# A change to a kernel

A Trainium2 kernel in raw Bass. Each change is traced through the code before it is run; then its result is given, and at the end why.

## The inputs

From the reference program:

~~~python
kernel_name = 'mk_metaformer_d2_conv_nchw1024_r4_6d2b71'
~~~

The reference program's inputs, by name, type and shape:

~~~text
x: float32 [16, 256, 16, 16]
L0_conv_conv_w: float32 [8, 8]
L0_conv_conv_b: float32 [8]
L0_conv_gn_w: float32 [8]
L0_conv_gn_b: float32 [8]
L0_ffn_gate_w: float32 [8, 256]
L0_ffn_w1: float32 [8, 512, 256]
L0_ffn_w2: float32 [8, 256, 512]
L0_ffn_w3: float32 [8, 512, 256]
L1_conv_weight: float32 [256, 256]
L1_conv_bias: float32 [256, 1]
L1_ffn_gate_w: float32 [256, 8]
L1_ffn_gate_b: float32 [8]
L1_ffn_w1: float32 [8, 256, 1024]
L1_ffn_b1: float32 [8, 1024]
L1_ffn_w2: float32 [8, 1024, 256]
L1_ffn_b2: float32 [8, 256]
~~~

## The kernel

This version passes the check below. Parts that the changes do not touch are left out, as marked.

~~~python
from contextlib import ExitStack
import concourse.bass as bass
from concourse import mybir
ALU = mybir.AluOpType
ACT = mybir.ActivationFunctionType
AX = mybir.AxisListType
F32 = mybir.dt.float32
F16 = mybir.dt.float16
I32 = mybir.dt.int32
U32 = mybir.dt.uint32
P = 128
NB, C, HW = 16, 256, 16
L = HW * HW
KC = C // P
HB = NB // 2
UT = L // P
NT = NB * UT
CG = 8
NG = P // CG
E = 8
FH = (512, 1024)
TILE = 256
TILES = (2 * NB * L + E * TILE) // TILE
GROUPS = TILES * TILE // P
XSCALE = 1024.0
BIG = 2.0 ** 14
def bass_metaformer(nc, x, conv_w, conv_b, gn_w, gn_b, gate0, w1, w2, w3, weight, bias,
                    gate1, gate1_b, v1, b1, v2, b2, out):
    ctx = ExitStack()
    with ctx:
        def sb(name, shape, dt=F32):
            return ctx.enter_context(nc.sbuf_tensor(name, shape, dt))
        def sem(name):
            return ctx.enter_context(nc.semaphore(name))
        def sem2(name):
            return [sem(f"{name}_{j}") for j in range(2)]
        rows_x = [nc.dram_tensor(f"rows_x{f}", (NT * P, 2 * C), F16, kind="Internal").ap() for f in range(2)]
        split_v = nc.dram_tensor("split_v", (E, P, 8 * FH[1]), F16, kind="Internal").ap()
        rows_y = [nc.dram_tensor(f"rows_y{f}", ((2 * NT + 2) * P, C), F32, kind="Internal").ap() for f in range(2)]
        bank = [ctx.enter_context(nc.psum_tensor(f"bank{n}", [P, 512], F32)) for n in range(8)]
# ... lines 41 to 45 left out
        region = sb("region", [P, 8192])
        wreg = sb("wreg", [P, 32768])
        line = region[:, 0:2048].rearrange("p (r k b l) -> p r k b l", r=2, k=KC, b=NB)
        sig = region[:, 2048:4096].rearrange("p (r k b l) -> p r k b l", r=2, k=KC, b=NB)
        rows = region[:, :].bitcast(F16).rearrange("p (t c) -> p t c", t=NT)
        gate_act = region[:, 0:2048].rearrange("p (h n) -> p h n", h=4)
        hid_hi = region[:, 2048:3072].bitcast(F16).rearrange("p (c n) -> p c n", n=TILE)
        hid_lo = region[:, 3072:4096].bitcast(F16).rearrange("p (c n) -> p c n", n=TILE)
        hid = region[:, 5120:6144].rearrange("p (h n) -> p h n", h=2)
        b2_all = region[:, 5632:7680].rearrange("p (e c) -> p e c", e=E)
        x_rows = region[:, 4096:4608].bitcast(F16).rearrange("p (g c) -> p g c", g=2)
        y_rows = region[:, 4608:5120].rearrange("p (g c) -> p g c", g=2)
        g = wreg[:, 0:8192].rearrange("p (k n) -> p k n", k=KC)
        gated = wreg[:, 8192:24576].rearrange("p (r k n) -> p r k n", r=2, k=KC)
        x_in = wreg[:, 16384:24576].rearrange("p (b k n) -> p b k n", b=NB, k=KC)
        w1_s = wreg[:, 0:8192].bitcast(F16).rearrange("p (e k s n) -> p e k s n", e=E, k=KC, s=2)
        w3_s = wreg[:, 8192:16384].bitcast(F16).rearrange("p (e k s n) -> p e k s n", e=E, k=KC, s=2)
        w2_s = wreg[:, 16384:24576].bitcast(F16).rearrange("p (e c s n) -> p e c s n", e=E, c=4, s=2)
        stage0 = wreg[:, 24576:30720].rearrange("p (j m n) -> p j m n", j=2, m=3)
        PIECES = 32
        piece_in = wreg[:, 24576:26624].rearrange("p (j m n) -> p j m n", j=2, m=2)
        piece_out = wreg[:, 26624:28672].bitcast(F16).rearrange("p (j m s n) -> p j m s n", j=2, m=2, s=2)
        sum_in = wreg[:, 30720:32256].rearrange("p (j n) -> p j n", j=3)
        v_s = wreg[:, 0:8192].bitcast(F16).rearrange("p (j q m s n) -> p j q m s n", j=2, q=4, m=2, s=2)
        mix = region[:, 5120:6144].rearrange("p (j r k n) -> p j r k n", j=2, r=2, k=KC)
        sig_mix = region[:, 6144:7168].rearrange("p (j k n) -> p j k n", j=2, k=KC)
        own = iter((region[:, a:b] for a, b in [(7168 + 64 * n, 7232 + 64 * n) for n in range(7)]))
        four = lambda v: v.rearrange("p (r k b) -> p r k b", r=2, k=KC)
        coef, a_gn, b_gn, soft, shift = (four(next(own)) for _ in range(5))
        ends = next(own)[:, 0:KC * NB].rearrange("p (k b) -> p k b", k=KC)
        soft_in = next(own)
        soft_t = region[0:64, 7616:7872].rearrange("p (a n) -> p a n", a=2)
        soft_s = region[0:64, 7872:7904].rearrange("p (a n) -> p a n", a=2)
        in_group = region[:, 7904:8032]
        conv_bd = region[:, 8032:8160]
        xn = sb("xn", [P, 2, UT, C])
        xt = sb("xt", [P, 2, KC, L])
        ident = sb("ident", [P, P])
        ident16 = sb("ident16", [P, P], F16)
        ones16 = sb("ones16", [P, 2], F16)
        small8 = region[0:CG, 8176:8176 + CG + 3]
        repeat8 = region[0:CG, 5120:5120 + P]
# ... lines 88 to 92 left out
        st_gn = xt[:, 0].rearrange("p k n -> p (k n)")[:, 0:384].rearrange("p (n s) -> p n s", s=6)
        x_cols = xt[:].rearrange("p j k n -> p (j k n)").bitcast(F16).rearrange(
            "p (j r s k n) -> p j r s k n", j=2, r=2, s=2, k=KC)
        conv1_nat = xn[:, 0].rearrange("p a c -> p (a c)").rearrange("p (q i) -> p q i", q=KC)
        gate0_nat = xt[0:E, 1].rearrange("p k n -> p (k n)")[:, 0:C]
        b1_nat = xt[0:64, 1].rearrange("p k n -> p (k n)")[:, C:C + P]
        gath0 = [[xn[:, 0], xn[:, 1], xt[:, 0], xt[:, 1]],
                 [wreg[:, 14336 + 512 * n:14848 + 512 * n].rearrange("p (a c) -> p a c", a=2) for n in range(4)]]
        gath1 = [wreg[:, 512 * n:512 * n + 512].rearrange("p (a c) -> p a c", a=2) for n in range(4)]
        quart = [v[:, j, h] for v in (xn, xt) for j in range(2) for h in range(2)]
        ex, hot1, hot2, eq, slot_f, incl, tot = (q.rearrange("p (t e) -> p t e", e=E) for q in quart[1:])
        hots16 = quart[0][:, 0:NT * E // 2].bitcast(F16).rearrange("p (t e) -> p t e", e=E)
        xn_all, xt_all = (v.rearrange("p j a c -> p (j a c)") for v in (xn[:], xt[:]))
        hot_lane = xn_all[:, 0:8 * P // 2].bitcast(F16).rearrange("p (b n) -> p b n", n=P)
        by_choice = lambda v: v.rearrange("p (k t) -> p k t", k=2)
        slot_i, lane_i, group_i = (by_choice(xn_all[:, 512 + 64 * q:576 + 64 * q].bitcast(U32)) for q in range(3))
        lane_f, group_f = (by_choice(xn_all[:, 512 + 64 * q:576 + 64 * q]) for q in range(2))
        id_f = by_choice(xt_all[:, 960:1024])
        hot_group = xt_all[:, 0:8 * GROUPS].bitcast(F16).rearrange("p (b v n) -> p b v n", v=2, n=GROUPS)
        hot_one = xt_all[:, 8 * GROUPS:12 * GROUPS].bitcast(F16).rearrange("p (b n) -> p b n", n=GROUPS)
        pad_f, sum_f, to_f = (xn_all[:, 704 + GROUPS * q:704 + GROUPS * (q + 1)] for q in range(3))
        conv1_wt = sb("conv1_wt", [P, KC, C])
# ... lines 115 to 123 left out
        moves = routed[:, 0:2 * GROUPS + 4].bitcast(U32).rearrange("p (g m) -> p g m", m=2)
        before16 = routed[:, 2 * GROUPS + 4:2 * GROUPS + 4 + P // 2].bitcast(F16)
        bias_rows = routed
        fetch_now, put_now = sb("fetch_now", [P, 2], U32), sb("put_now", [P, 2], U32)
        first_rows = sb("first_rows", [P, 2], U32)
        count16 = sb("count16", [P, P], F16)
        lane = sb("lane", [P, 3])
        b1_t = sb("b1_t", [P, E, 8])
        sum_piece = wreg[:, 32256:32256 + 2 * PIECES].rearrange("p (m q) -> p m q", m=2)
        own1 = iter(wreg[:, 32320 + 24 * n:32344 + 24 * n] for n in range(6))
        by_expert = lambda name: [sb(name, [P, E, 3]), next(own1).rearrange("p (e m) -> p e m", m=3)]
        peak, peak_all, pw, inv, scl = (by_expert(name) for name in ("peak", "peak_all", "pw", "inv", "scl"))
# ... lines 136 to 139 left out
        mean_gn, var_gn, rstd_gn = (wide[:, 256 + 64 * q:320 + 64 * q] for q in range(3))
        step = sem("vector_step")
        consts = sem("consts")
        params = sem("params")
        x_loaded = [sem(f"x_loaded_{q}") for q in range(4)]
        x_turned, x_copied = sem2("x_turned"), sem2("x_copied")
        stats = sem("stats")
        var_ready, sd_ready = sem("var_ready"), sem("sd_ready")
        norm_order = {0: 1, 4: 2, 1: 3, 2: 4, 3: 5}
        xn_ready, xn_turned, xt_ready, xt_used = sem2("xn_ready"), sem2("xn_turned"), sem2("xt_ready"), sem2("xt_used")
        bd_ready, lines_ready, gates_psum, sig_ready = sem("bd_ready"), sem("lines_ready"), sem("gates_psum"), sem("sig_ready")
        signed, pool_mid, gated_by_pool = sem("signed"), sem("pool_mid"), sem("gated_by_pool")
        gated_mid, gn_stats = sem("gated_mid"), sem("gn_stats")
        logit_ready, logit_turned, logit_sub, logit_exp = sem("logit_ready"), sem("logit_turned"), sem("logit_sub"), sem("logit_exp")
        soft_ready, soft_turned, shift_ready, shift_psum = sem("soft_ready"), sem("soft_turned"), sem("shift_ready"), sem("shift_psum")
        mix_ready, mix_psum, mix_sig, mix_out = sem2("mix_ready"), sem2("mix_psum"), sem2("mix_sig"), sem2("mix_out")
        mix_turned, mix_added = sem2("mix_turned"), sem2("mix_added")
        fin_turned, fin_copied, fin_stored = sem2("fin_turned"), sem2("fin_copied"), sem2("fin_stored")
        def pairs(eng, body, first=0):
            body(first)
            with eng.Fori(first + 1, HB) as i:
                body(i)
        def image_rows(v):
            return v.rearrange("p (b h w) -> p b h w", b=NB, h=HW)
        def gate_by_rows(eng, r, k):
            gates = sig[:, r, k, :, 0:HW].unsqueeze(3).to_broadcast([P, NB, HW, HW])
            return eng.tensor_tensor(image_rows(gated[:, r, k, :]), image_rows(g[:, k, :]), gates, ALU.mult)
        def gate_by_columns(eng, r, k):
            gates = sig[:, r, k, :, HW:2 * HW].unsqueeze(2).to_broadcast([P, NB, HW, HW])
            o = image_rows(gated[:, r, k, :])
            return eng.tensor_tensor(o, o, gates, ALU.mult)
        def free(eng, semaphore, count):
            if not isinstance(count, int) or count > 0:
                eng.wait_ge(semaphore, count)
        scratch = wreg[:, 32256:32768]
        nat_loaded, nat_turned, nat_copied, bias_loaded = sem("nat_loaded"), sem("nat_turned"), sem("nat_copied"), sem("bias_loaded")
        small_psum, small_ready = sem("small_psum"), sem("small_ready")
        gates_loaded = sem("gates_loaded")
        two = lambda name: [sem(f"{name}{f}") for f in range(2)]
        rows_hi, rows_ready = sem2("rows_hi"), sem2("rows_ready")
        logits_kept, exp_in, exp_out = sem2("logits_kept"), two("exp_in"), two("exp_out")
        hots_ready, counts_psum, moves_ready, rows_stored = two("hots_ready"), two("counts_psum"), two("moves_ready"), two("rows_stored")
        listed, list_taken = sem("listed"), sem("list_taken")
        fetches_copied, puts_copied = two("fetches_copied"), two("puts_copied")
        ids_listed = sem("ids_listed")
        y_used = [sem(f"y_used_{n}") for n in range(4)]
        y_gathered = [[sem(f"y_gathered_{n}") for n in range(4)], x_loaded]
        y_half = two("y_half")
        peak_ready, peak_spread = sem("peak_ready"), two("peak_spread")
        scan0_loaded = sem2("scan0_loaded")
        piece_loaded, piece_hi, piece_lo, piece_stored = sem("piece_loaded"), sem("piece_hi"), sem("piece_lo"), sem("piece_stored")
        sum_loaded, summed, peak1_ready = [sem(f"sum_loaded{j}") for j in range(3)], sem("summed"), sem("peak1_ready")
        v_loaded = sem2("v_loaded")
        stage_loaded = sem2("stage_loaded")
        w_scale, w_turned, w_hi, w_lo = two("w_scale"), sem("w_turned"), sem("w_hi"), sem("w_lo")
        before_again = sem("before_again")
        fac_ready = two("fac_ready")
        xr_loaded, xc_ready = ([two(f"{name}{r}_") for r in range(2)] for name in ("xr_loaded", "xc_ready"))
        z_ready, silu_done, hid_ready, hi_ready, lo_ready = two("z_ready"), two("silu_done"), sem("hid_ready"), two("hi_ready"), two("lo_ready")
        y_ready, y_copied, y_free = two("y_ready"), two("y_copied"), two("y_free")
        bias_added, conv_added = sem2("bias_added"), sem2("conv_added")
        block = ctx.enter_context(nc.Block())
        @block.sync
        def _(sp):
            for q in range(4):
                sp.dma_start(x_in[:, 4 * q:4 * q + 4].rearrange("p b k n -> p (b k) n"),
                             x[4 * q:4 * q + 4].rearrange("b (k p) l -> p (b k) l", p=P)).then_inc(x_loaded[q], 16)
            sp.dma_start(conv1_nat, weight.rearrange("(q p) i -> p q i", p=P)).then_inc(nat_loaded, 16)
            sp.dma_start(gate0_nat, gate0).then_inc(nat_loaded, 16)
            sp.dma_start(b1_nat, b1.rearrange("e (c n) -> (e c) n", n=P)).then_inc(nat_loaded, 16)
            sp.dma_start(small8[:, 0:CG], conv_w.rearrange("o i -> i o"), allow_slow_non_contiguous=True).then_inc(params, 16)
            for c, v in enumerate((conv_b, gn_w, gn_b)):
                sp.dma_start(small8[:, CG + c:CG + c + 1], v.rearrange("(c a) -> c a", a=1)).then_inc(params, 16)
            sp.dma_start(gate_w[:, 1], gate1.rearrange("(k p) e -> p k e", p=P)).then_inc(gates_loaded, 16)
            def load_stage0(e, j, loaded):
                for m, w in enumerate((w1, w3)):
                    sp.dma_start(stage0[:, j, m].rearrange("p (c d) -> p c d", c=4),
                                 w[bass.ds(e, 1)].rearrange("a (c p) d -> p (a c) d", p=P)).then_inc(loaded[j], 16)
                sp.dma_start(stage0[:, j, 2].rearrange("p (c h) -> p c h", c=KC),
                             w2[bass.ds(e, 1)].rearrange("a (c p) h -> p (a c) h", p=P)).then_inc(loaded[j], 16)
            v1_rows, v2_rows = v1.rearrange("e (k p) f -> (e k) p f", p=P), v2.rearrange("e (q c p) d -> (e q) p c d", c=2, p=P)
            def load_half(to, m, n):
                if m == 0:
                    return sp.dma_start(to, v1_rows[bass.ds(n // 2, 1), :, bass.ds(n % 2 * 512, 512)].rearrange("a p f -> p (a f)"))
                return sp.dma_start(to.rearrange("p (c d) -> p c d", c=2), v2_rows[bass.ds(n, 1)].rearrange("a p c d -> p (a c) d"))
            def store_rows(f, i):
                for j in range(2):
                    sp.wait_ge(rows_ready[j], HB * f + i + 1)
                sp.dma_start(rows_x[f][bass.ds(i * 4 * P, 4 * P)].rearrange("(t p) c -> p t c", p=P),
                             rows[:, bass.ds(4 * i, 4), :]).then_inc(rows_stored[f], 16)
            def load_outputs(f, i, side=0):
                by_token = rows_y[f][0:2 * NT * P].rearrange("(k t p) c -> p k t c", k=2, p=P)
                for q in range(4):
                    free(sp, y_used[q], HB * f + i - (1 - f))
                    sp.dma_start((gath0[side], gath1)[f][q],
                                 by_token[:, :, bass.ds(4 * i + q, 1), :].rearrange("p k t c -> p (k t) c")
                                 ).then_inc(y_gathered[side][q], 16)
            for j in range(2):
                load_stage0(j, j, scan0_loaded)
            for n in range(2 * PIECES):
                free(sp, summed, n - 2)
                load_half(sum_in[:, n % 3], n % 2, n // 2).then_inc(sum_loaded[n % 3], 16)
            with sp.Fori(0, HB // 2 - 1) as h:
                for j in range(2):
                    store_rows(0, 2 * h + j)
                    sp.wait_ge(peak_ready, 2 * h + j + 1)
                    load_stage0(2 * h + j + 2, j, scan0_loaded)
            for j in range(2):
                store_rows(0, HB - 2 + j)
                sp.wait_ge(peak_ready, E - 1 + j)
                load_stage0(j, j, stage_loaded)
            with sp.Fori(1, E // 2) as i:
                for j in range(2):
                    sp.wait_ge(w_turned, 6 * (2 * i + j - 1))
                    load_stage0(2 * i + j, j, stage_loaded)
            def turn_rows(f, n):
                for r in range(2):
                    sp.wait_ge(xr_loaded[r][f], 16 * (n + 1))
                    to = x_cols[:, bass.ds(n % 2, 1), r].rearrange("p j s k n -> p (j s k) n")
                    sp.dma_start_transpose(to, x_rows[:, r]).then_inc(xc_ready[r][f], 16)
            def load_piece(n):
                slot, piece = (n, n) if isinstance(n, int) else (n % 2, n % PIECES)
                for m in range(2):
                    load_half(piece_in[:, bass.ds(slot, 1), m].rearrange("p j n -> p (j n)"), m, piece).then_inc(piece_loaded, 16)
            def store_piece(n):
                sp.dma_start(split_v[bass.ds(n % PIECES // 4, 1), :, bass.ds(n % 4 * (2 * FH[1]), 2 * FH[1])].rearrange("a p n -> p (a n)"),
                             piece_out[:, bass.ds(n % 2, 1)].rearrange("p j m s n -> p (j m s n)")).then_inc(piece_stored, 16)
            def load_v(e):
                for q in range(4):
                    sp.dma_start(v_s[:, e % 2, q].rearrange("p m s n -> p (m s n)"),
                                 split_v[e, :, q * 2 * FH[1]:(q + 1) * 2 * FH[1]]).then_inc(v_loaded[e % 2], 16)
            def turn_tiles(f):
                sp.wait_ge(moves_ready[f], 1)
                edges = [sp.value_load(bounds[0:1, e:e + 1], min_val=0, max_val=TILES) for e in range(E + 1)]
                turn_rows(f, 0)
                turn_rows(f, 1)
                if f == 0:
                    sp.wait_ge(w_turned, 6 * E)
                    load_piece(0)
                for e in range(E):
                    with sp.Fori(edges[e], edges[e + 1]) as n:
                        sp.wait_ge(z_ready[f], 4 * n + 4)
                        turn_rows(f, n + 2)
                        if f == 0:
                            with sp.Fori(n, n + 1) as m:
                                sp.wait_ge(piece_loaded, 32 * m + 32)
                            load_piece(n + 1)
                            split = sp.snap(n + 1)
                            sp.wait_ge(piece_lo, split)
                            store_piece(n)
                    if f == 1 and e < E - 2:
                        with sp.Fori(edges[e + 1], edges[e + 1] + 1) as m:
                            sp.wait_ge(y_ready[1], m)
                        load_v(e + 2)
                return edges[E]
            total = turn_tiles(0)
            for waited, each, more in ((piece_loaded, 32, 32), (piece_stored, 16, 0), (xc_ready[0][0], 16, 32),
                                       (xc_ready[1][0], 16, 32), (y_free[0], 32, 16)):
                with sp.Fori(total, total + 1) as m:
                    sp.wait_ge(waited, each * m + more)
            sp.dma_start(bias_rows[:], bias.rearrange("c a -> (c a)").partition_broadcast(P)).then_inc(bias_loaded, 16)
            for i in range(HB):
                load_outputs(0, i, i % 2)
            for e in range(2):
                load_v(e)
            with sp.Fori(0, HB) as i:
                store_rows(1, i)
            total = turn_tiles(1)
            for r in range(2):
                sp.wait_ge(xc_ready[r][1], 16 * total + 32)
            sp.wait_ge(y_free[1], 32 * total + 16)
            pairs(sp, lambda i: load_outputs(1, i))
        CONSTS = 17
        @block.gpsimd
        def _(pool):
            ones, wide_i = scratch[:, 0:P], scratch[:, 2 * P:3 * P].bitcast(I32)
            nc.gpsimd.memset(ones, 1.0).then_inc(consts, 1)
# ... lines 317 to 354 left out
            def fetch(f, r, row_list):
                nc.gpsimd.indirect_dma_start(x_rows[:, r, :], None, rows_x[f],
                                             bass.IndirectOffsetOnAxis(ap=row_list, axis=0)
                                             ).then_inc(xr_loaded[r][f], 16)
            def after(n, waits):
                with pool.Fori(n, n + 1) as m:
                    waits(m)
            def spread_peaks(f):
                nc.gpsimd.partition_all_reduce(peak_all[f][:].rearrange("p e m -> p (e m)"), peak[f][:].rearrange("p e m -> p (e m)"),
                                               P, bass.bass_isa.ReduceOp.max).then_inc(peak_spread[f], 1)
            def feed_experts(f):
# ... lines 366 to 377 left out
                def put(n):
                    pool.wait_ge(y_free[f], 32 * n + 16)
                    nc.gpsimd.tensor_copy(put_now[:], moves[:, bass.ds(2 * n, 2), 1]).then_inc(puts_copied[f], 1)
                    def may_put(m):
                        pool.wait_ge(puts_copied[f], m + 1)
                        pool.wait_ge(y_copied[f], m + 1)
                    after(n, may_put)
                    for g_ in range(2):
                        nc.gpsimd.indirect_dma_start(rows_y[f], bass.IndirectOffsetOnAxis(ap=put_now[:, g_:g_ + 1], axis=0),
                                                     y_rows[:, g_, :], None).then_inc(y_free[f], 16)
                def fetch_next(n):
                    if not isinstance(n, int):
                        for r in range(2):
                            pool.wait_ge(xr_loaded[r][f], 16 * n + 16)
                    nc.gpsimd.tensor_copy(fetch_now[:], moves[:, bass.ds(2 * n, 2), 0]).then_inc(fetches_copied[f], 1)
                    after(n, lambda m: pool.wait_ge(fetches_copied[f], m + 1))
                    for r in range(2):
                        after(n, lambda m: pool.wait_ge(xc_ready[r][f], 16 * m + 16))
                        fetch(f, r, fetch_now[:, r:r + 1])
                fetch_next(0)
                with pool.Fori(0, total) as n:
                    fetch_next(n + 1)
                    put(n)
                def all_done(m):
                    for r in range(2):
                        pool.wait_ge(xr_loaded[r][f], 16 * m + 48)
                    pool.wait_ge(y_free[f], 32 * m + 48)
                after(total - 1, all_done)
            def add_bias(i):
                for j in range(2):
                    pool.wait_ge(xn_ready[j], HB * 2 + i + 1)
                    t = tok[:, bass.ds(4 * i + 2 * j, UT), :]
                    nc.gpsimd.tensor_tensor(t, t, bias_rows[:].unsqueeze(1).to_broadcast([P, UT, C]), ALU.add
                                            ).then_inc(bias_added[j], 1)
            for f in range(2):
                feed_experts(f)
                if f == 0:
                    pool.wait_ge(bias_loaded, 16)
                    with pool.Fori(0, HB) as i:
                        add_bias(i)
                    for j in range(2):
# ... lines 419 to 422 left out
        def _(pe):
            def norm_turn(s, i, j):
                pe.wait_ge(xn_ready[j], HB * s + i + 1)
                free(pe, xt_ready[j], HB * s + i)
                to = turn[j][:].rearrange("p (k n) -> p k n", k=KC)
                for k in range(KC):
                    for h in range(UT):
                        last = pe.transpose(to[:, k, h * P:(h + 1) * P], xn[:, j, h, k * P:(k + 1) * P], ident[:])
                last.then_inc(xn_turned[j], 1)
            def turn_images(i):
                for j in range(2):
                    pe.wait_ge(x_loaded[i // 2], 16)
                    free(pe, x_copied[j], i)
                    to = turn[j][:].rearrange("p (h c) -> p h c", h=UT)
                    for h in range(UT):
                        for k in range(KC):
                            last = pe.transpose(to[:, h, k * P:(k + 1) * P], x_in[:, 2 * i + j, k, h * P:(h + 1) * P], ident[:])
                    last.then_inc(x_turned[j], 1)
# ... lines 441 to 452 left out
            def turn_normed(i):
                for j in range(2):
                    norm_turn(0, i, j)
# ... lines 456 to 469 left out
            def mix_sums(i, j):
                pe.wait_ge(mix_ready[j], i + 1)
                free(pe, mix_sig[j], i)
                for k in range(KC):
                    for r in range(2):
                        u = 2 * i + j
                        last = pe.matmul(zb[j][:, k * L:(k + 1) * L], mix[:, j, r, k], gated[:, r, k, u * L:(u + 1) * L],
                                         start=(r == 0), stop=(r == 1))
                last.then_inc(mix_psum[j], 1)
            def turn_gated(i, j):
                pe.wait_ge(mix_out[j], i + 1)
                free(pe, mix_added[j], i)
                to = turn[j][:].rearrange("p (h c) -> p h c", h=UT)
                for h in range(UT):
                    for k in range(KC):
                        last = pe.transpose(to[:, h, k * P:(k + 1) * P], sig_mix[:, j, k, h * P:(h + 1) * P], ident[:])
                last.then_inc(mix_turned[j], 1)
# ... lines 487 to 493 left out
            def router(f, i, j):
                pe.wait_ge(xt_ready[j], HB * (2 * f + 1) + i + 1)
                free(pe, logits_kept[j], HB * f + i)
                for h in range(UT):
                    for k in range(KC):
                        last = pe.matmul(zb[j][:, h * E:(h + 1) * E], xt[:, j, k, h * P:(h + 1) * P],
                                         gate_w[:, f, k], start=(k == 0), stop=(k == KC - 1))
                last.then_inc(xt_used[j], 1)
            def routing(f):
                def units(i):
                    for j in range(2):
                        norm_turn(2 * f + 1, i, j)
                    for j in range(2):
                        router(f, i, j)
# ... lines 508 to 514 left out
                def lists(i, start=False, stop=False):
                    for b in range(8):
                        pe.wait_ge(ids_listed, 8 * HB * f + 8 * i + b + 1)
                        pe.matmul(yb[:, 0:2 * GROUPS], hot_lane[:, b], hot_group[:, b].rearrange("p v n -> p (v n)"),
                                  start=start and b == 0, stop=stop and b == 7).then_inc(list_taken, 1)
                lists(0, start=True)
                with pe.Fori(1, HB - 1) as i:
                    lists(i)
                lists(HB - 1, stop=True)
# ... lines 524 to 542 left out
            PARTS = ((0, 0), (0, 1), (1, 0))
# ... lines 544 to 576 left out
            def experts(f, edges):
# ... lines 578 to 581 left out
                for e in range(E):
                    if f == 1:
                        pe.wait_ge(v_loaded[e % 2], 64 * (e // 2 + 1))
                    with pe.Fori(edges[e], edges[e + 1]) as n:
                        for r in range(2):
                            pe.wait_ge(xc_ready[r][f], 16 * n + 16)
                        for h in range(halves):
                            up(f, e, h, n % 2)
# ... lines 590 to 599 left out
            def mix_channels(i, j):
                pe.wait_ge(xt_ready[j], HB * 2 + i + 1)
                free(pe, conv_added[j], i)
                for h in range(UT):
                    for k in range(KC):
                        last = pe.matmul(zb[j][:, h * C:(h + 1) * C], xt[:, j, k, h * P:(h + 1) * P], conv1_wt[:, k],
                                         start=(k == 0), stop=(k == KC - 1))
                last.then_inc(xt_used[j], 1)
            def turn_ahead(i):
                for j in range(2):
                    mix_channels(i, j)
                    norm_turn(2, i + 1, j)
            for j in range(2):
                norm_turn(2, 0, j)
            turn_ahead(0)
            with pe.Fori(1, HB - 1) as i:
                turn_ahead(i)
            for j in range(2):
# ... lines 618 to 621 left out
            def turn_result(i):
                for j in range(2):
                    for h in range(UT):
                        pe.wait_ge(y_used[2 * j + h], HB + i + 1)
                    free(pe, fin_copied[j], i)
                    to = turn[j][:].rearrange("p (k n) -> p k n", k=KC)
                    for k in range(KC):
                        for h in range(UT):
                            last = pe.transpose(to[:, k, h * P:(h + 1) * P], xn[:, j, h, k * P:(k + 1) * P], ident[:])
                    last.then_inc(fin_turned[j], 1)
            pairs(pe, turn_result)
        @block.scalar
        def _(act):
            def deviation(s):
                act.wait_ge(var_ready, norm_order[s])
                r, v = (rstd[:], var[:]) if s < 4 else (rstd_gn, var_gn)
                act.activation(r, v, ACT.Sqrt).then_inc(sd_ready, 1)
            def copy_images(i):
                for j in range(2):
                    act.wait_ge(x_turned[j], i + 1)
                    act.activation(tok[:, bass.ds(4 * i + 2 * j, UT), :].rearrange("p h c -> p (h c)"),
                                   turn[j][:], ACT.Copy).then_inc(x_copied[j], 1)
# ... lines 644 to 650 left out
            deviation(0)
            with act.Fori(0, HB) as i:
                for j in range(2):
                    act.wait_ge(xn_turned[j], i + 1)
# ... lines 655 to 657 left out
            def sum_pieces(first, end):
                for n in range(first, end):
                    act.wait_ge(sum_loaded[n % 3], 16 * (n // 3 + 1))
                    act.activation(sum_in[:, n % 3], sum_in[:, n % 3], ACT.Abs, accum_out=sum_piece[:, n % 2, n // 2:n // 2 + 1]
                                   ).then_inc(summed, 1)
# ... lines 663 to 673 left out
            def mix_gates(i):
                for j in range(2):
                    act.wait_ge(mix_psum[j], i + 1)
                    free(act, mix_turned[j], i)
                    for k in range(KC):
                        last = act.activation(sig_mix[:, j, k], zb[j][:, k * L:(k + 1) * L], ACT.Sigmoid,
                                              bias=shift[:, 1, k, bass.ds(2 * i + j, 1)])
                    last.then_inc(mix_sig[j], 1)
            pairs(act, mix_gates)
            def to_columns(s, i, j):
                act.wait_ge(xn_turned[j], HB * s + i + 1)
                free(act, xt_used[j], HB * (s - 1) + i)
                act.activation(xt[:, j].rearrange("p k n -> p (k n)"), turn[j][:], ACT.Copy).then_inc(xt_ready[j], 1)
            def route(f):
                deviation(2 * f + 1)
                def units(i):
                    for j in range(2):
                        act.wait_ge(xn_ready[j], HB * (2 * f + 1) + i + 1)
                        act.activation(rows[:, bass.ds(4 * i + 2 * j, UT), 0:C], xn[:, j], ACT.Copy, scale=XSCALE
                                       ).then_inc(rows_hi[j], 1)
                        to_columns(2 * f + 1, i, j)
                pairs(act, units)
                act.wait_ge(exp_in[f], 1)
                act.activation(ex, logits, ACT.Exp).then_inc(exp_out[f], 1)
                with act.Fori(0, HB) as i:
                    for b in range(8):
                        act.wait_ge(listed, 8 * HB * f + 8 * i + b + 1)
                        if b % 2 == 0:
                            act.activation(hot_group[:, b, 0], hot_one[:, b], ACT.Copy, scale=lane[:, 0:1])
                        act.activation(hot_group[:, b, 1], hot_one[:, b], ACT.Copy,
                                       scale=id_f[:, b % 2, bass.ds(4 * i + b // 2, 1)]).then_inc(ids_listed, 1)
            def split_hi(n):
                with act.Fori(n, n + 1) as m:
                    act.wait_ge(piece_loaded, 32 * m + 32)
                with act.Fori(n, n + 1) as m:
                    act.wait_ge(piece_stored, 16 * m)
                for m in range(2):
                    act.activation(piece_out[:, bass.ds(n % 2, 1), m, 0].rearrange("p j n -> p (j n)"),
                                   piece_in[:, bass.ds(n % 2, 1), m].rearrange("p j n -> p (j n)"), ACT.Copy,
                                   scale=scl[1][:, bass.ds(n % PIECES // 4, 1), m:m + 1].rearrange("p a b -> p (a b)")
                                   ).then_inc(piece_hi, 1)
            def experts(f, edges):
                halves = FH[f] // (2 * P)
                act.wait_ge(fac_ready[f], 1)
                for e in range(E):
                    with act.Fori(edges[e], edges[e + 1]) as n:
                        for h in range(halves):
                            if f == 0:
                                for c in (2 * h, 2 * h + 1):
                                    act.wait_ge(z_ready[0], 2 * halves * n + c + 1)
                                    act.activation(gate_act[:, h, (c % 2) * TILE:(c % 2 + 1) * TILE], zb[c][:, 0:TILE], ACT.Silu,
                                                   scale=fac[f][:, 0, e:e + 1]).then_inc(silu_done[f], 1)
                                for c in (2 * h, 2 * h + 1):
                                    act.wait_ge(hid_ready, 2 * halves * n + c + 1)
                                    act.activation(hid_hi[:, c], hid[:, h, (c % 2) * TILE:(c % 2 + 1) * TILE], ACT.Copy
                                                   ).then_inc(hi_ready[f], 1)
                            else:
                                act.wait_ge(z_ready[1], halves * n + h + 1)
# ... lines 732 to 755 left out
            deviation(2)
            with act.Fori(0, HB) as i:
                for j in range(2):
                    to_columns(2, i, j)
            route(1)
            experts(1, [edge(e) for e in range(E + 1)])
            def store_result(i):
                for j in range(2):
                    act.wait_ge(fin_turned[j], i + 1)
                    free(act, fin_stored[j], 16 * i)
                    act.activation(xt[:, j].rearrange("p k n -> p (k n)"), turn[j][:], ACT.Copy).then_inc(fin_copied[j], 1)
                for j in range(2):
                    act.wait_ge(fin_copied[j], i + 1)
                    act.dma_start(out[bass.ds(2 * i + j, 1)].rearrange("a (k p) l -> p (a k) l", p=P), xt[:, j]
                                  ).then_inc(fin_stored[j], 16)
# ... lines 771 to 774 left out
        def _(dve):
            done = [0]
            def chain(ins):
                done[0] += 1
                ins.then_inc(step, 1)
                dve.wait_ge(step, done[0])
# ... lines 781 to 796 left out
            def tile_stats(s, i, j):
                for h in range(UT):
                    t = 4 * i + 2 * j + h
                    dve.bn_stats(st[:, bass.ds(t, 1), :].rearrange("p a b -> p (a b)"),
                                 tok[:, bass.ds(t, 1), :].rearrange("p a b -> p (a b)")).then_inc(stats, 1)
            def norm(s, i, j):
                if s % 2:
                    free(dve, rows_ready[j], HB * (s // 2) + i)
                free(dve, xn_turned[j], HB * s + i)
                for h in range(UT):
                    t = 4 * i + 2 * j + h
                    last = dve.tensor_scalar(xn[:, j, h], tok[:, bass.ds(t, 1), :].rearrange("p a b -> p (a b)"),
                                             mean[:, bass.ds(t, 1)], rstd[:, bass.ds(t, 1)], ALU.subtract, ALU.mult)
                last.then_inc(xn_ready[j], 1)
            with dve.Fori(0, HB) as i:
                for j in range(2):
                    dve.wait_ge(x_copied[j], i + 1)
# ... lines 814 to 816 left out
            def norm_units(i):
                for j in range(2):
                    norm(0, i, j)
# ... lines 820 to 836 left out
            def channel_stats(r, k):
                for b in range(NB):
                    dve.bn_stats(st_gn[:, (r * KC + k) * NB + b, :], gated[:, r, k, b * L:(b + 1) * L]).then_inc(gn_stats, 1)
            def maxima(k):
                return dve.tensor_reduce(ends[:, k], gated[:, 1, k, :].rearrange("p (b n) -> p b n", b=NB), AX.X, ALU.max)
# ... lines 842 to 891 left out
            def masks(i, j):
                free(dve, mix_psum[j], i)
                for r in range(2):
                    for k in range(KC):
                        last = dve.tensor_scalar(mix[:, j, r, k], in_group[:], coef[:, r, k, bass.ds(2 * i + j, 1)],
                                                 None, ALU.mult)
                last.then_inc(mix_ready[j], 1)
            masks(0, 0)
            masks(0, 1)
            def gate_units(i, more):
                for j in range(2):
                    dve.wait_ge(mix_sig[j], i + 1)
                    dve.tensor_tensor(sig_mix[:, j], sig_mix[:, j], g[:, :, bass.ds((2 * i + j) * L, L)],
                                      ALU.mult).then_inc(mix_out[j], 1)
                    if more:
                        masks(i + 1, j)
                for j in range(2):
# ... lines 909 to 911 left out
                for j in range(2):
                    dve.wait_ge(mix_added[j], i + 1)
                    tile_stats(1, i, j)
            with dve.Fori(0, HB - 1) as i:
                gate_units(i, True)
            gate_units(HB - 1, False)
            dve.wait_ge(stats, NT * 2)
            def scan0_peaks(e, j):
                dve.wait_ge(scan0_loaded[j], 24 * (e - j) + 48)
                dve.tensor_reduce(peak[0][:, bass.ds(e, 1), :].rearrange("p a m -> p (a m)"), stage0[:, j], AX.X, ALU.max,
                                  apply_absolute_value=True).then_inc(peak_ready, 1)
            def route(f):
                s = 2 * f + 1
                deviations(s, C, 1e-5)
                def keep_logits(i):
                    for j in range(2):
                        dve.wait_ge(xt_used[j], HB * (s - 1) + i + 1)
                        dve.tensor_copy(logits[:, bass.ds(4 * i + 2 * j, UT), :],
                                        zb[j][:, 0:UT * E].rearrange("p (t e) -> p t e", e=E)).then_inc(logits_kept[j], 1)
                def units(i, i_odd, before=None):
                    for j in range(2):
                        norm(s, i, j)
                    if f == 0:
                        scan0_peaks(i, i_odd)
                    if before is not None:
                        keep_logits(before)
                    for j in range(2):
                        dve.wait_ge(rows_hi[j], HB * f + i + 1)
                        at = rows[:, bass.ds(4 * i + 2 * j, UT), :]
                        dve.scalar_tensor_tensor(at[:, :, C:2 * C], xn[:, j], XSCALE, at[:, :, 0:C], ALU.mult, ALU.subtract
                                                 ).then_inc(rows_ready[j], 1)
                units(0, 0)
                units(1, 1, before=0)
                with dve.Fori(1, HB // 2) as h:
                    for j in range(2):
                        units(2 * h + j, j, before=2 * h + j - 1)
# ... lines 948 to 1012 left out
                def lists(i):
                    for b in range(8):
                        q, k = divmod(b, 2)
                        at = lambda v: v[:, k, bass.ds(4 * i + q, 1)]
                        if f or not isinstance(i, int):
                            dve.wait_ge(list_taken, 8 * HB * f + 8 * i + b - 7)
                        dve.tensor_scalar(hot_lane[:, b], count16[:], at(lane_f), None, ALU.is_equal)
                        if b % 2:
                            dve.tensor_scalar(hot_group[:, b, 0], count16[:, 0:GROUPS], at(group_f), lane[:, 0:1],
                                              ALU.is_equal, ALU.mult)
                        dve.tensor_scalar(hot_one[:, b], count16[:, 0:GROUPS], at(group_f), None, ALU.is_equal).then_inc(listed, 1)
# ... lines 1024 to 1034 left out
                chain(dve.tensor_scalar(moves[:, 0:GROUPS - 2, 0], moves[:, 2:GROUPS, 1], NT * P - 1, None, ALU.bitwise_and))
                chain(dve.memset(moves[:, GROUPS - 2:GROUPS + 2, 0], 0))
                dve.tensor_scalar(first_rows[:], moves[:, 0:2, 1], NT * P - 1, None, ALU.bitwise_and).then_inc(moves_ready[f], 1)
            def scales(f):
                at = lambda v: v[f][:].rearrange("p e m -> p (e m)")
                dve.wait_ge(peak_spread[f], 1)
                chain(dve.tensor_scalar(at(pw).bitcast(U32), at(peak_all).bitcast(U32), 0x7F800000, None, ALU.bitwise_and))
                chain(dve.tensor_scalar(at(pw), at(pw), 2.0 ** -40, None, ALU.max))
                chain(dve.reciprocal(at(inv), at(pw)))
                dve.tensor_scalar(at(scl), at(inv), BIG, None, ALU.mult).then_inc(w_scale[f], 1)
                dve.wait_ge(w_scale[f], 1)
            def peaks1():
                dve.wait_ge(summed, 2 * PIECES)
                dve.tensor_reduce(peak[1][:, :, 2], b1_t[:], AX.X, ALU.max, apply_absolute_value=True)
                dve.tensor_reduce(peak[1][:, :, 0:2].rearrange("p e m -> p m e"),
                                  sum_piece.rearrange("p m (e q) -> p m e q", e=E), AX.X, ALU.max).then_inc(peak1_ready, 1)
            def split_lo(n):
                with dve.Fori(n, n + 1) as m:
                    dve.wait_ge(piece_hi, 2 * m + 2)
                for m in range(2):
                    hi, lo = (piece_out[:, bass.ds(n % 2, 1), m, s_].rearrange("p j n -> p (j n)") for s_ in range(2))
                    last = dve.scalar_tensor_tensor(lo, piece_in[:, bass.ds(n % 2, 1), m].rearrange("p j n -> p (j n)"),
                                                    scl[1][:, bass.ds(n % PIECES // 4, 1), m:m + 1].rearrange("p a b -> p (a b)"),
                                                    hi, ALU.mult, ALU.subtract)
                last.then_inc(piece_lo, 1)
            def lows0(e):
                for q in range(6):
                    m, k = divmod(q, 2)
                    dve.wait_ge(w_hi, 6 * e + q + 1)
                    if m < 2:
                        to, hi = ((w1_s, w3_s)[m][:, e, k, s_, :] for s_ in (1, 0))
                        src = zb[q][:]
                    else:
                        to, hi = (w2_s[:, e, 2 * k:2 * k + 2, s_, :] for s_ in (1, 0))
                        src = turn[k][:].rearrange("p (c n) -> p c n", c=2)
                    dve.scalar_tensor_tensor(to, src, scl[0][:, e, m:m + 1], hi, ALU.mult, ALU.subtract).then_inc(w_lo, 1)
            def factors(f):
                p = [pw[f][:, :, m] for m in range(3)]
                if f == 0:
                    chain(dve.tensor_scalar(fac[f][:, 0], p[0], 2.0 ** -24, None, ALU.mult))
                    chain(dve.tensor_scalar(fac[f][:, 1], inv[f][:, :, 0], 2.0 ** -27, None, ALU.mult))
# ... lines 1076 to 1085 left out
            def experts(f, edges):
                halves = FH[f] // (2 * P)
                for e in range(E):
                    with dve.Fori(edges[e], edges[e + 1]) as n:
                        for h in range(halves):
                            if f == 1:
# ... lines 1092 to 1145 left out
            def combine_tiles(i, side):
                for j in range(2):
                    combine(0, i, j, None, side)
                for q in range(4):
                    dve.wait_ge(y_used[q], i + 1)
                    t = 4 * i + q
                    dve.bn_stats(st[:, bass.ds(t, 1), :].rearrange("p a b -> p (a b)"),
                                 tok[:, bass.ds(t, 1), :].rearrange("p a b -> p (a b)")).then_inc(stats, 1)
            with dve.Fori(0, E // 2) as h:
                for side in range(2):
                    combine_tiles(2 * h + side, side)
            dve.wait_ge(stats, NT * 3)
            deviations(2, C, 1e-6)
            def add_mixed(i):
                for j in range(2):
                    dve.wait_ge(xt_used[j], HB + i + 1)
                    dve.wait_ge(bias_added[j], i + 1)
                    t = tok[:, bass.ds(4 * i + 2 * j, UT), :].rearrange("p h c -> p (h c)")
                    dve.tensor_tensor(t, t, zb[j][:], ALU.add).then_inc(conv_added[j], 1)
                for j in range(2):
                    dve.wait_ge(conv_added[j], i + 1)
                    tile_stats(3, i, j)
            for j in range(2):
                norm(2, 0, j)
            with dve.Fori(0, HB - 1) as i:
                for j in range(2):
                    norm(2, i + 1, j)
# ... lines 1173 to 1177 left out
            def final_units(i):
                for j in range(2):
                    free(dve, fin_turned[j], i)
                    combine(1, i, j, xn[:, j])
            pairs(dve, final_units)
_INS = ["x", "L0_conv_conv_w", "L0_conv_conv_b", "L0_conv_gn_w", "L0_conv_gn_b", "L0_ffn_gate_w", "L0_ffn_w1",
        "L0_ffn_w2", "L0_ffn_w3", "L1_conv_weight", "L1_conv_bias", "L1_ffn_gate_w", "L1_ffn_gate_b", "L1_ffn_w1",
        "L1_ffn_b1", "L1_ffn_w2", "L1_ffn_b2"]
def kernel(**inputs):
# ... lines 1187 to 1193 left out
    for name in _INS:
# ... lines 1195 to 1198 left out
        args.append(nc.dram_tensor(f"in_{name}_dram", a.shape, _mybir.dt.from_np(a.dtype), kind="ExternalInput").ap())
    args.append(nc.dram_tensor("out_dram", (NB, C, L), _mybir.dt.float32, kind="ExternalOutput").ap())
# ... lines 1201 to 1204 left out
~~~

## The check

Each version is built for the chip and then run in the instruction-level simulator with its race detector on. The run must end, and the outputs must be finite and agree with the reference within bounds. A version can fail by a data race, a semaphore race, a deadlock, NaN or inf, wrong values, a read of memory that it has not written, or a refusal by the build. The simulator fills memory that was never written with NaN and refuses most reads of bytes that still belong to an earlier tile. The race detector takes semaphore waits and drains, with what follows from them, as order. Queue order serves between TensorE's matmuls and transposes, except in the row-tile case below; on another engine it does not order a compute instruction's write after an earlier compute instruction's read, whatever the distance. It also counts as data races, when nothing orders them, two engines on one PSUM bank and 32-partition quadrant, reads included; two matmuls from different row tiles of one tiling mode into one bank and quadrant; and two Pool instructions in which different Q7 cores both read or both write the same 16 partitions, the cores being counted from each operand's start partition. A wait on an engine's compute instruction covers its earlier compute instructions. Most reads of SBUF or PSUM bytes last written under another tensor's name are refused, padding included.

## Change 1, to the kernel above

~~~diff
--- before.py
+++ after.py
@@ -64,7 +64,7 @@
         stage0 = wreg[:, 24576:30720].rearrange("p (j m n) -> p j m n", j=2, m=3)
         PIECES = 32
         piece_in = wreg[:, 24576:26624].rearrange("p (j m n) -> p j m n", j=2, m=2)
-        piece_out = wreg[:, 26624:28672].bitcast(F16).rearrange("p (j m s n) -> p j m s n", j=2, m=2, s=2)
+        piece_out = wreg[:, 26624:29696].bitcast(F16).rearrange("p (j m s n) -> p j m s n", j=3, m=2, s=2)
         sum_in = wreg[:, 30720:32256].rearrange("p (j n) -> p j n", j=3)
         v_s = wreg[:, 0:8192].bitcast(F16).rearrange("p (j q m s n) -> p j q m s n", j=2, q=4, m=2, s=2)
         mix = region[:, 5120:6144].rearrange("p (j r k n) -> p j r k n", j=2, r=2, k=KC)
@@ -263,7 +263,7 @@
                     load_half(piece_in[:, bass.ds(slot, 1), m].rearrange("p j n -> p (j n)"), m, piece).then_inc(piece_loaded, 16)
             def store_piece(n):
                 sp.dma_start(split_v[bass.ds(n % PIECES // 4, 1), :, bass.ds(n % 4 * (2 * FH[1]), 2 * FH[1])].rearrange("a p n -> p (a n)"),
-                             piece_out[:, bass.ds(n % 2, 1)].rearrange("p j m s n -> p (j m s n)")).then_inc(piece_stored, 16)
+                             piece_out[:, bass.ds(n % 3, 1)].rearrange("p j m s n -> p (j m s n)")).then_inc(piece_stored, 16)
             def load_v(e):
                 for q in range(4):
                     sp.dma_start(v_s[:, e % 2, q].rearrange("p m s n -> p (m s n)"),
@@ -276,24 +276,27 @@
                 if f == 0:
                     sp.wait_ge(w_turned, 6 * E)
                     load_piece(0)
+                    load_piece(1)
                 for e in range(E):
                     with sp.Fori(edges[e], edges[e + 1]) as n:
                         sp.wait_ge(z_ready[f], 4 * n + 4)
                         turn_rows(f, n + 2)
                         if f == 0:
                             with sp.Fori(n, n + 1) as m:
-                                sp.wait_ge(piece_loaded, 32 * m + 32)
-                            load_piece(n + 1)
+                                sp.wait_ge(piece_stored, 16 * m)
                             split = sp.snap(n + 1)
                             sp.wait_ge(piece_lo, split)
                             store_piece(n)
+                            with sp.Fori(n, n + 1) as m:
+                                sp.wait_ge(piece_loaded, 32 * m + 64)
+                            load_piece(n + 2)
                     if f == 1 and e < E - 2:
                         with sp.Fori(edges[e + 1], edges[e + 1] + 1) as m:
                             sp.wait_ge(y_ready[1], m)
                         load_v(e + 2)
                 return edges[E]
             total = turn_tiles(0)
-            for waited, each, more in ((piece_loaded, 32, 32), (piece_stored, 16, 0), (xc_ready[0][0], 16, 32),
+            for waited, each, more in ((piece_loaded, 32, 64), (piece_stored, 16, 0), (xc_ready[0][0], 16, 32),
                                        (xc_ready[1][0], 16, 32), (y_free[0], 32, 16)):
                 with sp.Fori(total, total + 1) as m:
                     sp.wait_ge(waited, each * m + more)
@@ -705,10 +708,8 @@
             def split_hi(n):
                 with act.Fori(n, n + 1) as m:
                     act.wait_ge(piece_loaded, 32 * m + 32)
-                with act.Fori(n, n + 1) as m:
-                    act.wait_ge(piece_stored, 16 * m)
                 for m in range(2):
-                    act.activation(piece_out[:, bass.ds(n % 2, 1), m, 0].rearrange("p j n -> p (j n)"),
+                    act.activation(piece_out[:, bass.ds(n % 3, 1), m, 0].rearrange("p j n -> p (j n)"),
                                    piece_in[:, bass.ds(n % 2, 1), m].rearrange("p j n -> p (j n)"), ACT.Copy,
                                    scale=scl[1][:, bass.ds(n % PIECES // 4, 1), m:m + 1].rearrange("p a b -> p (a b)")
                                    ).then_inc(piece_hi, 1)
@@ -1052,7 +1053,7 @@
                 with dve.Fori(n, n + 1) as m:
                     dve.wait_ge(piece_hi, 2 * m + 2)
                 for m in range(2):
-                    hi, lo = (piece_out[:, bass.ds(n % 2, 1), m, s_].rearrange("p j n -> p (j n)") for s_ in range(2))
+                    hi, lo = (piece_out[:, bass.ds(n % 3, 1), m, s_].rearrange("p j n -> p (j n)") for s_ in range(2))
                     last = dve.scalar_tensor_tensor(lo, piece_in[:, bass.ds(n % 2, 1), m].rearrange("p j n -> p (j n)"),
                                                     scl[1][:, bass.ds(n % PIECES // 4, 1), m:m + 1].rearrange("p a b -> p (a b)"),
                                                     hi, ALU.mult, ALU.subtract)
~~~

### Trace

1. The hunks, in order.
- `piece_out` grows from `wreg[:, 26624:28672]` (j=2) to `wreg[:, 26624:29696]` (j=3).
- `store_piece` reads slot `n % 3` instead of `n % 2`.
- `turn_tiles`, f == 0: `load_piece(1)` joins the prologue. The loop body becomes: `piece_stored >= 16n`, `piece_lo >= n+1`, `store_piece(n)`, `piece_loaded >= 32n+64`, `load_piece(n+2)`.
- The final SP wait on `piece_loaded` goes from `32*total+32` to `32*total+64`.
- `split_hi` loses its wait on `piece_stored` and writes slot `n % 3`.
- `split_lo` uses slot `n % 3` of `piece_out`. `piece_in` keeps two slots.

2. Shape and space. 29696 − 26624 = 3072 fp32 = 6144 fp16 = 3 × 2 × 2 × 512, so n stays 512. The new bytes 28672:29696 lie inside the same tensor `wreg`, below `sum_in` at 30720, and inside `stage0` (24576:30720). No allocation grows. `stage0` is last read by the weight transposes. SP waits `w_turned >= 6 * E` before `load_piece(0)`, and ScalarE writes slot 2 only after a `piece_loaded` wait, so that write follows the transposes. Slot 2 is written by `split_hi(2)` and `split_lo(2)` before `store_piece(2)`, through `piece_hi >= 6` and `piece_lo >= 3`.

3. The index `n % 3`. It enters as `bass.ds(n % 3, 1)` on a loop value, with results 0..2 against j=3. The Trainium skill does not say how a remainder by 3 of a register value is lowered. The printed lines show nothing illegal: three engines compute the same slot for the same n, and the range fits. A build refusal is not supported by any printed line.

4. The semaphore `piece_loaded`. Its increments come from `load_piece`:
`load_half(piece_in[:, bass.ds(slot, 1), m]..., m, piece).then_inc(piece_loaded, 16)` for m in 0, 1, so 32 per piece, on one semaphore for both slots.
Its waits are in `split_hi`: `act.wait_ge(piece_loaded, 32 * m + 32)`, and on SP.
In the passing version SP issued `load_piece(n + 1)` only after `sp.wait_ge(piece_loaded, 32 * m + 32)`. The value 32n+32 could then be reached only by pieces 0..n, because no later load existed before that value was seen.

5. The new prologue, by hand. After `sp.wait_ge(w_turned, 6 * E)` SP issues four DMAs with no wait between them:
- A: piece 0, m=0, slot 0, +16
- B: piece 0, m=1, slot 0, +16
- C: piece 1, m=0, slot 1, +16
- D: piece 1, m=1, slot 1, +16
`split_hi(0)` waits for 32 and then reads `piece_in[:, 0, 0]` and `piece_in[:, 0, 1]`, the destinations of A and B. Is 32 reached only by A and B? The Trainium skill, "DMA: Bandwidth & Descriptors", states that completion is not first-in-first-out per issuing engine, and that with two transfers in flight on one semaphore the early completions of the later one can fill the count the earlier one is waited for; it asks for one semaphore per in-flight slot. So A with C, or C with D, or partial counts of all four, also make 32.

6. Does something else order ScalarE's first wait after all four have landed, or C and D after the value 32? SP's first wait on `piece_loaded` comes in trip n=0, `>= 64`, and it stands after `sp.wait_ge(piece_lo, split)` with split = 1, which itself follows `split_hi(0)`. It is therefore later than the ScalarE wait. The call site of `split_hi` is in the left-out part of `experts`. The printed ScalarE waits in that loop, `z_ready[0]` and `hid_ready`, follow from `xc_ready`, raised by `turn_rows(f, 0)` and `turn_rows(f, 1)`, which SP issues before the piece loads. They carry no knowledge of A to D. The wait for 32 can be met by different sets of increments, and the increments of C and D are unordered with it. This holds on every schedule, since it follows from the absence of a wait between B and C. It is a semaphore race at tile 0.

7. The consequence for data. The read of `piece_in` slot 0 by `split_hi(0)` rests on that same wait, so it is not soundly ordered after A and B either. This follows the wait in ScalarE's program, so the ambiguous wait is met first.

8. Later trips of `piece_loaded`. Trip 0: SP waits 64, then issues piece 2. `split_hi(1)` waits 64, which only pieces 0 and 1 can supply. Trip 1: SP waits 96, issues piece 3; `split_hi(2)` waits 96. Trip 20: SP waits 704 = 32 × 22, issues piece 22; `split_hi(21)` waits 704. From trip 0 on, each load is issued behind a wait for the full count so far. Only the prologue is faulty. At the end, pieces 0..total+1 have been loaded, 32·(total+2) = 32·total+64, which matches the changed final wait.

9. Reuse of `piece_in`. `load_piece(n + 2)` overwrites slot n % 2, read by `split_hi(n)` and `split_lo(n)`. SP has just passed `piece_lo >= n+1`; `split_lo(n)` waited `piece_hi >= 2n+2`, so both readers are done. The slot agrees too: the static `load_piece(1)` takes slot 1, and the dynamic n+2 takes (n+2) % 2.

10. The removed wait on `piece_stored`. `split_hi(n)` overwrites slot n % 3, last read by `store_piece(n-3)`. Chain for n=3: ScalarE waits `piece_loaded >= 128`, which needs piece 3, issued in trip 1 after `piece_stored >= 16`, that is store 0 complete. For n=20: 672 needs piece 20, issued in trip 18 after `piece_stored >= 288`, stores 0..17 complete; 17 % 3 = 20 % 3 = 2. The chain holds. `split_lo(n)` follows `split_hi(n)` through `piece_hi` and inherits it.

11. The semaphore `piece_stored`. SP waits 16n before issuing store n, so one store is in flight at a time and each value is unambiguous. Trip 0 waits for 0. The final wait `16 * total` covers stores 0..total−1 before `load_v` reads `split_v`. For n ≥ 32 the rewrite of `split_v` at `n % PIECES` is ordered behind the earlier store by the same waits.

12. Deadlock. In trip n SP waits `piece_lo >= n+1`, needing `split_hi(n)`, needing piece n, issued in trip n−2 or the prologue. `piece_loaded >= 32n+64` needs piece n+1, issued in trip n−1 or the prologue. `turn_rows(f, n + 2)` precedes these waits as before. Every wait points to an earlier issue, so no cycle forms.

13. Weighing. Space, slot reuse, the dropped ScalarE wait and the final counts all close. One fault is certain on every schedule: `load_piece(0)` and `load_piece(1)` put four transfers on `piece_loaded` with no wait between, while `split_hi(0)` waits for half the total. The unsound read of `piece_in` slot 0 comes after it and derives from it. A refusal over `n % 3` is only a remote possibility. The forecast is a semaphore race on `piece_loaded` at value 32.

Verdict before the run: it fails with a semaphore race (chance of passing: 6 in 100).

### Result

The version failed with a semaphore race.

~~~text
SemaphoreRace: Activation (I-12030) waits for semaphore $204 piece_loaded >= 32, which can be met by SP (I-398) (incremented it to 16), SP (I-399) (incremented it to 32) and also by SP (I-400) (incremented it to 48), SP (I-401) (incremented it to 64): on hardware the wait may pass after either.
~~~

## Trying a fix

Step 5 of the trace found it: SP I-398 and I-399 are `load_piece(0)`, I-400 and I-401 `load_piece(1)`, all unordered before Activation I-12030 waits for 32 in `split_hi(0)`. SP has to see 32 on `piece_loaded` before it issues I-400.

~~~diff
--- before.py
+++ after.py
@@ -277,4 +277,5 @@
                     sp.wait_ge(w_turned, 6 * E)
                     load_piece(0)
+                    sp.wait_ge(piece_loaded, 32)
                     load_piece(1)
                 for e in range(E):
~~~

Only piece 0 can now supply the first 32, and piece 1's increments are ordered after those that `split_hi(0)` counts. Later loads already follow a wait for 32n+64. The new wait depends only on two DMAs already issued, so it adds no deadlock, and totals stay unchanged. The three slots remain ordered through `piece_stored` and the next `piece_loaded`. Left-out uses of `wreg` and a hidden second fault are the remaining risks. Chance of passing: 91 in 100.

The patched version passed the check.

The run confirms the wait between the two prologue loads, and with it the three slots and the dropped ScalarE wait in the simulator; the patched version was not run on a chip. The patch cures the fault and gives up only the overlap of pieces 0 and 1 in the prologue. "SP has to see 32" is too strong: a semaphore for each `piece_in` slot, with recounted waits, would also serve. By the printed lines, so would a wait for `32 * m + 64` in `split_hi`: piece n+1 is issued before that wait needs it, and piece n+2 only after `split_hi(n)` and `split_lo(n)`. Neither was run.

## Why change 1 failed

The rule is in the Trainium skill, "DMA: Bandwidth & Descriptors": completion is not first-in-first-out per issuing engine, and a later transfer's increments can fill a count meant for an earlier one on a shared semaphore. In the original kernel `sp.wait_ge(piece_loaded, 32 * m + 32)` stood before `load_piece(n + 1)` and prevented this.

The result could be wrong on hardware: that page reports stale reads in one trn2 test program from this pattern, and ScalarE could read `piece_in` slot 0 before it has landed.

The trace in hindsight. Steps 5 and 6 decided it, and they hold. The doubt of step 3 about `n % 3` is settled: the kernel was built, and the patched version passed with that index. The stale read of step 7 rests on the same wait and goes with the added `sp.wait_ge(piece_loaded, 32)`. Steps 2, 6 and 12 rested partly on left-out lines: the weight transposes behind `w_turned`, the call sites of `split_hi` and `split_lo`, and the producer of `hid_ready`.

To carry over. When a change deepens a DMA prefetch on one shared semaphore, check the prologue as well as the loop: no increment that a wait does not count may help to fill its count. Issuing each further load behind a wait for the full count so far does this; so does a semaphore for each slot, or a reader that waits for the full count of every load that may be in flight.
